# A change to a kernel

A Trainium2 kernel in raw Bass. Each change is traced through the code before it is run; then its result is given, and at the end why.

## The inputs

The reference program's inputs, by name, type and shape:

~~~text
x: float32 [64, 64, 512]
cond_1024: float32 [64, 256]
L0_cond_W3: float32 [256, 512]
L0_cond_b3: float32 [512]
L0_cond_W2: float32 [512, 512]
L0_cond_b2: float32 [512]
L0_ffn_W_base: float32 [512, 512]
L0_ffn_b_base: float32 [512]
L0_ffn_A_s: float32 [512, 16]
L0_ffn_B_s: float32 [16, 512]
L0_ffn_A_r: float32 [6, 512, 16]
L0_ffn_B_r: float32 [6, 16, 512]
L0_ffn_W_router: float32 [512, 6]
L0_ffn_b_router: float32 [6]
~~~

## The kernel

This version passes the check below. Parts that the changes do not touch are left out, as marked.

~~~python
import concourse.bass as bass
from concourse import mybir
from contextlib import ExitStack
def adaln_ffn(nc, x, cond, W3, b3, W2, b2, W_base, b_base, A_s, B_s, A_r, B_r, W_router, b_router, out):
    F32 = mybir.dt.float32
    F32R = mybir.dt.float32r
    ALU = mybir.AluOpType
    ACT = mybir.ActivationFunctionType
    AX = mybir.AxisListType
    P = 128
    B, N, D = x.shape
    Q = cond.shape[1]
    E, _, R = A_r.shape
    KC = D // P
    QC = Q // P
    TG = 512
    TT = TG // P
    BG = TG // N
    NG = B * N // TG
    S = 32
    NQ = P // S
    ONE = E
    SH = 16
    RO = 32
    WARM_LOAD, WARM_W3 = 9, 4
    assert ONE < SH and SH + R <= RO and RO + E * R == P and TT == KC and NG % 2 == 0 and NG >= 4
    x_groups = x.rearrange("b n d -> (b n) d").rearrange("(g t p) d -> g p t d", t=TT, p=P)
    x_quarters = x.rearrange("b n d -> (b n) d").rearrange("(g b i) (q f) -> g q i b f", b=TG // S, i=S, q=NQ)
    out_groups = out.rearrange("b n d -> (b n) d").rearrange("(g t p) d -> g p t d", t=TT, p=P)
    ctx = ExitStack()
    with ctx:
        def sb(name, shape, dt=F32):
            return ctx.enter_context(nc.sbuf_tensor(name, shape, dt))
        def bank(name):
            return ctx.enter_context(nc.psum_tensor(name, [P, 512], F32))
        def sem(name):
            return ctx.enter_context(nc.semaphore(name))
        edge = sb("edge", [P, 480])
        x_nat = [sb(f"x_nat{i}", [P, TT, D]) for i in range(2)]
        x_quart = [sb(f"x_quart{i}", [P, TG // S, KC * S]) for i in range(2)]
        xT = [sb(f"xT{i}", [P, TG]) for i in range(2)]
        out_nat = [sb(f"out_nat{i}", [P, TT, D]) for i in range(2)]
        x1_sum = sb("x1_sum", [P, KC, TG])
        x1_full = sb("x1_full", [P, KC, TG])
        x1_hi = [sb(f"x1_hi{i}", [P, KC, TG], F32R) for i in range(2)]
        x1_lo = [sb(f"x1_lo{i}", [P, KC, TG], F32R) for i in range(2)]
        y_hi = sb("y_hi", [P, KC, TG], F32R)
        y_lo = sb("y_lo", [P, KC, TG], F32R)
        h_sb = sb("h_sb", [P, TG])
        hw_full = sb("hw_full", [P, TG])
        hw_hi = sb("hw_hi", [P, TG], F32R)
        hw_lo = sb("hw_lo", [P, TG], F32R)
        W2_f = sb("W2_f", [P, KC, D])
        Wb_f = sb("Wb_f", [P, KC, D])
        Wd_f = sb("Wd_f", [P, KC, P])
        Wu_f = sb("Wu_f", [P, D])
        W2_hi = sb("W2_hi", [P, KC, D], F32R)
        W2_lo = sb("W2_lo", [P, KC, D], F32R)
        Wb_hi = sb("Wb_hi", [P, KC, D], F32R)
        Wb_lo = sb("Wb_lo", [P, KC, D], F32R)
# ... lines 61 to 68 left out
        vsum_head = sb("vsum_head", [P, KC, BG])
# ... lines 70 to 73 left out
        W3_sb = sb("W3_sb", [P, QC, D])
        cond_sb = sb("cond_sb", [B, Q])
        condT = sb("condT", [P, QC, B])
        qT = sb("qT", [P, KC, B])
        b3_sb = sb("b3_sb", [P, KC])
        b2_sb = sb("b2_sb", [P, KC])
        h_bias = sb("h_bias", [P, 1])
        ident = sb("ident", [P, P])
# ... lines 82 to 91 left out
        rden = sb("rden", [P, TT])
        w_full = sb("w_full", [P, TT, E])
        w_nat = sb("w_nat", [P, TT, S])
        w_pack = sb("w_pack", [P, TT, S], F32R)
        wT = sb("wT", [P, P])
        pick_one = sb("pick_one", [S, P])
        m2_ps = [bank(f"m2_ps{t}") for t in range(TT)]
        m1_ps = [bank(f"m1_ps{m}") for m in range(KC - 1)] + [m2_ps[2]]
        hT = bank("hT")
        q_ps = m1_ps
        head_ps = [m2_ps[0], m2_ps[1], m2_ps[3], hT]
        x_loaded = [sem(f"x_loaded{i}") for i in range(2)]
        head_loaded = [sem(f"head_loaded{t}") for t in range(TT)]
        head_turned = sem("head_turned")
        quart_loaded = [sem(f"quart_loaded{i}") for i in range(2)]
        stored = [sem(f"stored{i}") for i in range(2)]
        cond_loaded, W3_loaded, b3_loaded, b2_loaded = sem("cond_loaded"), sem("W3_loaded"), sem("b3_loaded"), sem("b2_loaded")
        W2_loaded = [sem(f"W2_loaded{c}") for c in range(KC)]
        Wb_loaded, Wd_loaded, Wu_loaded = sem("Wb_loaded"), sem("Wd_loaded"), sem("Wu_loaded")
        bias_loaded = sem("bias_loaded")
        idle_ready = sem("idle_ready")
        zeroed, ident_ready, const_ready = sem("zeroed"), sem("ident_ready"), sem("const_ready")
        bias_ready = sem("bias_ready")
        condT_done, condT_copied, q_done, qT_ready = sem("condT_done"), sem("condT_copied"), sem("q_done"), sem("qT_ready")
        W2_hi_ready, Wb_hi_ready, Wd_hi_ready, Wu_hi_ready = sem("W2_hi_ready"), sem("Wb_hi_ready"), sem("Wd_hi_ready"), sem("Wu_hi_ready")
        W2_lo_ready, Wb_lo_ready, Wd_lo_ready, Wu_lo_ready = sem("W2_lo_ready"), sem("Wb_lo_ready"), sem("Wd_lo_ready"), sem("Wu_lo_ready")
        vsum_head_ready = sem("vsum_head_ready")
        xT_ready, vsum_ready, x1_sum_ready, x1_full_ready = sem("xT_ready"), sem("vsum_ready"), sem("x1_sum_ready"), sem("x1_full_ready")
        x1_hi_ready, x1_lo_ready = sem("x1_hi_ready"), sem("x1_lo_ready")
        m1_done, y_full_ready, y_hi_ready, y_lo_ready = sem("m1_done"), sem("y_full_ready"), sem("y_hi_ready"), sem("y_lo_ready")
        h_done, h_ready = sem("h_done"), sem("h_ready")
# ... lines 123 to 128 left out
        GATE_STEPS = 9
        UP_TILES = (2, 0, 1, 3)
        block = ctx.enter_context(nc.Block())
        def per_batch(ap):
            return ap.rearrange("p (b n) -> p b n", n=N)
        def nth(g, par, unit):
            return (g + par) * (unit // 2)
        def turned(g, c):
            return KC * (g - 1) + c + 1
        def steps(eng, step):
            for g in range(3):
                step(g, g % 2)
            with eng.Fori(0, (NG - 4) // 2) as pair:
                for half in range(2):
                    step(pair * 2 + (3 + half), (3 + half) % 2)
            step(NG - 1, (NG - 1) % 2)
        def place(g):
            return tuple(isinstance(g, int) and g == n for n in (0, 1, NG - 1))
        def load_A_r(eng, chunks):
            for k in chunks:
                eng.dma_start(Wd_f[:, k, RO:P].rearrange("p (e r) -> p e r", r=R),
                              A_r[:, k * P:(k + 1) * P, :].rearrange("e p r -> p e r")).then_inc(Wd_loaded, 16)
        @block.sync
        def _(sp):
            def at(groups, g):
                if isinstance(g, int):
                    return groups[g]
                view = groups[bass.ds(g, 1)]
                return view.rearrange("a p t d -> (a p) t d") if len(view.shape) == 4 else \
                    view.rearrange("a q p t d -> (a q) p t d")
            def load_quarters(g, par):
                quarters = at(x_quarters, g)
                for q in range(NQ):
                    sp.dma_start(x_quart[par][q * S:(q + 1) * S, :, :], quarters[q]).then_inc(quart_loaded[par], 16)
            for t in range(TT):
                sp.dma_start(x_nat[0][:, t, :], x_groups[0][:, t, :]).then_inc(head_loaded[t], 16)
            sp.dma_start(W3_sb[:, :, :], W3.rearrange("(k p) d -> p k d", p=P)).then_inc(W3_loaded, 16)
            for c in range(KC):
                sp.dma_start(W2_f[:, c, :], W2.rearrange("(p c) n -> p c n", c=KC)[:, c, :]).then_inc(W2_loaded[c], 16)
            sp.dma_start(Wb_f[:, :, :], W_base.rearrange("(k p) d -> p k d", p=P)).then_inc(Wb_loaded, 16)
            sp.wait_ge(zeroed, 3)
            sp.dma_start(Wd_f[:, :, 0:E], W_router.rearrange("(k p) e -> p k e", p=P)).then_inc(Wd_loaded, 16)
            sp.dma_start(Wd_f[:, :, SH:SH + R], A_s.rearrange("(k p) r -> p k r", p=P)).then_inc(Wd_loaded, 16)
            load_A_r(sp, range(KC // 2, KC))
            load_quarters(1, 1)
            sp.dma_start(b2_sb[:, :], b2.rearrange("(k p) -> p k", p=P), allow_slow_non_contiguous=True).then_inc(b2_loaded, 16)
            sp.wait_ge(zeroed, 4)
            sp.dma_start(Wu_f[ONE:ONE + 1, :], b_base.rearrange("(a d) -> a d", a=1)).then_inc(Wu_loaded, 16)
            sp.dma_start(Wu_f[SH:SH + R, :], B_s).then_inc(Wu_loaded, 16)
            sp.dma_start(Wu_f[RO:P, :], B_r.rearrange("e r d -> (e r) d")).then_inc(Wu_loaded, 16)
            def store(g, par, added=(2, 3, 3, 4)):
                for t in range(TT):
                    sp.wait_ge(out_ready, TT * g + added[t])
                    sp.dma_start(at(out_groups, g)[:, t, :], out_nat[par][:, t, :]).then_inc(stored[par], 16)
            def step(g, par, first=False):
                if not (isinstance(g, int) and g + 2 >= NG):
                    if not first:
                        sp.wait_ge(xT_ready, turned(g, KC - 1))
                    load_quarters(g + 2, par)
                if not first:
                    store(g - 1, 1 - par)
                if not (isinstance(g, int) and g + 1 >= NG):
                    sp.dma_start(x_nat[1 - par][:, :, :], at(x_groups, g + 1)).then_inc(x_loaded[1 - par], 16)
                    sp.wait_ge(wT_ready, g + 1)
                    for q in range(NQ):
                        spread = wT[q * S:q * S + E, :].unsqueeze(1).to_broadcast([E, R, P])
                        sp.dma_start(gatesT[RO:P, q * P:(q + 1) * P], spread).then_inc(gates_spread, 16)
            step(0, 0, first=True)
            with sp.Fori(0, (NG - 4) // 2) as pair:
                for half in range(2):
                    step(pair * 2 + (1 + half), (1 + half) % 2)
            for g in range(NG - 3, NG):
                step(g, g % 2)
            store(NG - 1, (NG - 1) % 2, (1, 2, 3, 4))
            for par in range(2):
                sp.wait_ge(stored[par], 16 * TT * (NG // 2))
        @block.gpsimd
        def _(pool):
            nc.gpsimd.memset(ident[:, :], 0.0).then_inc(zeroed, 1)
            nc.gpsimd.memset(earlier[:, :, :], 1.0).then_inc(zeroed, 1)
            nc.gpsimd.memset(Wd_f[:, :, :], 0.0).then_inc(zeroed, 1)
            nc.gpsimd.memset(Wu_f[:, :], 0.0).then_inc(zeroed, 1)
            pool.wait_ge(zeroed, 2)
            nc.gpsimd.affine_select(out=ident[:, :], in_=ident[:, :], compare_op=ALU.not_equal, fill=1.0,
                                    base=0, pattern=[[-1, P]], channel_multiplier=1).then_inc(ident_ready, 1)
            nc.gpsimd.affine_select(out=earlier[:, :, :], in_=earlier[:, :, :], compare_op=ALU.is_gt, fill=0.0,
                                    base=0, pattern=[[1, E], [-1, E]], channel_multiplier=0).then_inc(const_ready, 1)
            nc.gpsimd.memset(w_pack[:, :, :].bitcast(F32), 0.0).then_inc(pick_step, 1)
            nc.gpsimd.memset(pick_one[:, :], 0.0).then_inc(pick_step, 1)
            nc.gpsimd.memset(w_nat[:, :, :], 0.0).then_inc(const_ready, 1)
            nc.gpsimd.memset(gatesT[0:RO, :], 1.0).then_inc(const_ready, 1)
            nc.gpsimd.memset(w_quads[:, :].bitcast(F32), 0.0).then_inc(const_ready, 1)
            pool.wait_ge(pick_step, 2)
            nc.gpsimd.memset(w_pack[:, :, 2 * E:2 * E + 1].bitcast(F32), 1.0).then_inc(const_ready, 1)
            experts = pick_one[:, RO:P].rearrange("p (e r) -> p e r", r=R)
            nc.gpsimd.affine_select(out=experts, in_=experts, compare_op=ALU.not_equal, fill=1.0,
                                    base=0, pattern=[[-1, E], [0, R]], channel_multiplier=1).then_inc(pick_step, 1)
            nc.gpsimd.affine_select(out=pick_one[:, 0:RO], in_=pick_one[:, 0:RO], compare_op=ALU.not_equal, fill=1.0,
                                    base=-2 * E, pattern=[[0, RO]], channel_multiplier=1).then_inc(pick_step, 1)
            pool.wait_ge(pick_step, 4)
            nc.gpsimd.affine_select(out=experts, in_=experts, compare_op=ALU.not_equal, fill=1.0,
                                    base=-E, pattern=[[-1, E], [0, R]], channel_multiplier=1).then_inc(pick_step, 1)
            def scale(g, c):
                n = KC * g + c
                pool.wait_ge(x1_sum_ready, n + 1)
                pool.wait_ge(x1_lo_ready, n + 1 - KC)
                nc.gpsimd.tensor_tensor(per_batch(x1_full[:, c, :]), per_batch(x1_sum[:, c, :]),
                                        qT[:, c, bass.ds(BG * g, BG)].unsqueeze(2).to_broadcast([P, BG, N]),
                                        ALU.mult).then_inc(x1_full_ready, 1)
            def W_rest(lo, full, hi, ready):
                nc.gpsimd.tensor_tensor(lo, full, hi.bitcast(F32), ALU.subtract).then_inc(ready, 1)
            for c in range(KC):
                pool.wait_ge(W2_hi_ready, c + 1)
                W_rest(W2_lo[:, c, :], W2_f[:, c, :], W2_hi[:, c, :], W2_lo_ready)
            pool.wait_ge(Wd_hi_ready, 1)
            W_rest(Wd_lo[:, :, :], Wd_f[:, :, :], Wd_hi[:, :, :], Wd_lo_ready)
            for k in range(KC):
                pool.wait_ge(Wb_hi_ready, k + 1)
                W_rest(Wb_lo[:, k, :], Wb_f[:, k, :], Wb_hi[:, k, :], Wb_lo_ready)
            scale(1, 0)
            scale(1, 1)
            pool.wait_ge(Wu_hi_ready, 1)
            W_rest(Wu_lo[:, :], Wu_f[:, :], Wu_hi[:, :], Wu_lo_ready)
            for c in range(2, KC):
                scale(1, c)
            with pool.Fori(2, NG) as g:
                for c in range(KC):
                    scale(g, c)
        @block.scalar
        def _(act):
            act.dma_start(cond_sb[:, :], cond).then_inc(cond_loaded, 16)
            act.dma_start(b3_sb[:, :], b3.rearrange("(p c) -> p c", c=KC)).then_inc(b3_loaded, 16)
            act.wait_ge(ident_ready, 1)
            nc.scalar.activation(h_bias[:, :], ident[:, ONE:ONE + 1], ACT.Copy).then_inc(bias_ready, 1)
            act.wait_ge(bias_ready, 1)
            act.dma_start(h_bias[0:E, :], b_router.rearrange("(e a) -> e a", a=1)).then_inc(bias_loaded, 16)
            def x1_split(g, par, c):
                act.wait_ge(x1_full_ready, KC * g + c + 1)
                nc.scalar.activation(x1_hi[par][:, c, :], x1_full[:, c, :], ACT.Copy).then_inc(x1_hi_ready, 1)
            def relu(g, m, first):
                n = KC * g + m
                act.wait_ge(m1_done, n + 1)
                nc.scalar.activation(y_hi[:, m, :], m1_ps[m][:, :], ACT.Relu,
                                     bias=b2_sb[:, m:m + 1]).then_inc(y_hi_ready, 1)
                nc.scalar.activation(m1_ps[m][:, :], m1_ps[m][:, :], ACT.Relu,
                                     bias=b2_sb[:, m:m + 1]).then_inc(y_full_ready, 1)
            act.wait_ge(condT_done, 1)
            nc.scalar.activation(condT[:, :, :], m1_ps[0][:, 0:QC * B].rearrange("p (k b) -> p k b", b=B), ACT.Copy).then_inc(condT_copied, 1)
            act.wait_ge(zeroed, 3)
            load_A_r(act, range(KC // 2))
            act.wait_ge(b3_loaded, 16)
            def q_relu(c):
                act.wait_ge(q_done, c + 1)
                nc.scalar.activation(qT[:, c, :], q_ps[c][:, 0:B], ACT.Relu,
                                     bias=b3_sb[:, c:c + 1]).then_inc(qT_ready, 1)
            def W2_split(c):
                act.wait_ge(W2_loaded[c], 16)
                nc.scalar.activation(W2_hi[:, c, :], W2_f[:, c, :], ACT.Copy).then_inc(W2_hi_ready, 1)
            def x1_split_head(c):
                act.wait_ge(x1_full_ready, c + 1)
                nc.scalar.activation(x1_hi[0][:, c, :], head_ps[c][:, :], ACT.Copy).then_inc(x1_hi_ready, 1)
            q_relu(0)
            W2_split(0)
            q_relu(1)
            x1_split_head(0)
            q_relu(2)
            x1_split_head(1)
            q_relu(3)
            W2_split(1)
            W2_split(2)
            x1_split_head(2)
            W2_split(3)
            act.wait_ge(Wd_loaded, 16 * (2 + KC))
            nc.scalar.activation(Wd_hi[:, :, :], Wd_f[:, :, :], ACT.Copy).then_inc(Wd_hi_ready, 1)
            x1_split_head(3)
            act.wait_ge(Wb_loaded, 16)
            for k in range(KC):
                nc.scalar.activation(Wb_hi[:, k, :], Wb_f[:, k, :], ACT.Copy).then_inc(Wb_hi_ready, 1)
            act.wait_ge(b2_loaded, 16)
            act.wait_ge(bias_loaded, 16)
            def pick_round():
                act.wait_ge(pick_step, 5)
                for q in range(NQ):
                    nc.scalar.activation(pick[q * S:(q + 1) * S, :], pick_one[:, :], ACT.Copy).then_inc(pick_ready, 1)
            def w_spread(g):
                act.wait_ge(wT_ready, NG)
                for q in range(NQ):
                    nc.scalar.activation(w_quads[q * S:(q + 1) * S, q * P:(q + 1) * P], wT[q * S:(q + 1) * S, :],
                                         ACT.Copy).then_inc(w_quads_ready, 1)
            def hw_split(toks, n):
                act.wait_ge(hw_ready, n)
                nc.scalar.activation(hw_hi[:, toks], hw_full[:, toks], ACT.Copy).then_inc(hw_hi_ready, 1)
            act.wait_ge(const_ready, 5)
            def step(g, par):
                first, second, last = place(g)
                def split(c):
                    if not last:
                        x1_split(g + 1, 1 - par, c)
                for m in range(KC):
                    relu(g, m, first)
                    if m == 0 and not first:
                        hw_split(slice(0, TG), g)
                    if not first and m >= (2 if second else 1):
                        split(m - (2 if second else 1))
                if first:
                    act.wait_ge(Wu_loaded, 48)
                    nc.scalar.activation(Wu_hi[:, :], Wu_f[:, :], ACT.Copy).then_inc(Wu_hi_ready, 1)
                    pick_round()
                act.wait_ge(h_done, g + 1)
                if not first:
                    act.wait_ge(logit_ready, g)
                for q in range(NQ):
                    nc.scalar.activation(h_head[q * S:(q + 1) * S, :], hT[0:S, q * P:(q + 1) * P], ACT.Identity,
                                         bias=h_bias[0:S, 0:1]).then_inc(h_head_ready, 1)
                if last:
                    nc.scalar.activation(h_sb[:, :], hT[:, :], ACT.Identity, bias=h_bias[:, 0:1]).then_inc(h_ready, 1)
                if first:
                    split(0)
                    split(1)
                if second:
                    split(2)
                act.wait_ge(logit_ready, g + 1)
                nc.scalar.activation(expo[:, :, :], logit[:, :, :], ACT.Exp).then_inc(expo_ready, 1)
                if first:
                    split(2)
                if last:
                    w_spread(g)
                split(3)
                if last:
                    hw_split(slice(0, TG // 2), g + 1)
                    hw_split(slice(TG // 2, TG), g + 2)
            steps(act, step)
        @block.vector
        def _(dve):
            nc.vector.memset(idle[:, :], 0.0).then_inc(idle_ready, 1)
            def turn_x(g, par, c):
                if c == 0:
                    dve.wait_ge(quart_loaded[par], nth(g, par, 16 * NQ))
                nc.vector.transpose(xT[c % 2][:, :], x_quart[par][:, :, :].rearrange("p b (i c) -> p c b i", c=KC)[:, c]).then_inc(xT_ready, 1)
            def sum_x(g, c):
                dve.wait_ge(xT_ready, turned(g, c))
                nc.vector.tensor_reduce(vsum[c % 2][:, :], per_batch(xT[c % 2][:, :]), AX.X,
                                        ALU.add).then_inc(vsum_ready, 1)
            def add_sum(g, c):
                dve.wait_ge(vsum_ready, turned(g, c))
                dve.wait_ge(x1_full_ready, KC * g + c + 1 - KC)
                nc.vector.scalar_tensor_tensor(
                    out=per_batch(x1_sum[:, c, :]), in0=per_batch(xT[c % 2][:, :]), scalar=float(N),
                    in1=vsum[c % 2][:, :].unsqueeze(2).to_broadcast([P, BG, N]),
                    op0=ALU.mult, op1=ALU.add).then_inc(x1_sum_ready, 1)
            def x1_rest(g, par, c):
                dve.wait_ge(x1_hi_ready, KC * g + c + 1)
                nc.vector.tensor_tensor(x1_lo[par][:, c, :], x1_full[:, c, :],
                                        x1_hi[par][:, c, :].bitcast(F32), ALU.subtract).then_inc(x1_lo_ready, 1)
            def y_rest(g, m):
                dve.wait_ge(y_full_ready, KC * g + m + 1)
                nc.vector.tensor_tensor(y_lo[:, m, :], m1_ps[m][:, :],
                                        y_hi[:, m, :].bitcast(F32), ALU.subtract).then_inc(y_lo_ready, 1)
            def sum_head(c):
                dve.wait_ge(head_turned, c + 1)
                nc.vector.tensor_reduce(vsum_head[:, c, :], per_batch(head_ps[c][:, :]), AX.X,
                                        ALU.add).then_inc(vsum_head_ready, 1)
                dve.wait_ge(vsum_head_ready, c + 1)
                nc.vector.scalar_tensor_tensor(
                    out=per_batch(head_ps[c][:, :]), in0=per_batch(head_ps[c][:, :]), scalar=float(N),
                    in1=vsum_head[:, c, :].unsqueeze(2).to_broadcast([P, BG, N]),
                    op0=ALU.mult, op1=ALU.add).then_inc(x1_sum_ready, 1)
            def scale_head(c):
                dve.wait_ge(qT_ready, c + 1)
                dve.wait_ge(x1_sum_ready, c + 1)
                nc.vector.tensor_tensor(per_batch(head_ps[c][:, :]), per_batch(head_ps[c][:, :]),
                                        qT[:, c, 0:BG].unsqueeze(2).to_broadcast([P, BG, N]),
                                        ALU.mult).then_inc(x1_full_ready, 1)
            def rest_head(c):
                dve.wait_ge(x1_hi_ready, c + 1)
                nc.vector.tensor_tensor(x1_lo[0][:, c, :], head_ps[c][:, :],
                                        x1_hi[0][:, c, :].bitcast(F32), ALU.subtract).then_inc(x1_lo_ready, 1)
            sum_head(0)
            sum_head(1)
            scale_head(0)
            scale_head(1)
            rest_head(0)
            sum_head(2)
            scale_head(2)
            rest_head(1)
            sum_head(3)
            scale_head(3)
            rest_head(2)
            rest_head(3)
            dve.wait_ge(const_ready, 5)
            def rank_experts(g):
                done = GATE_STEPS * g
                dve.wait_ge(h_head_ready, NQ * (g + 1))
                nc.vector.transpose(h_nat[:, :, :], h_head[:, :].rearrange("p (b i) -> p b i", i=S)).then_inc(gate_step, 1)
                dve.wait_ge(gate_step, done + 1)
                nc.vector.tensor_reduce(lmax[:, :], gate_logits, AX.X, ALU.max).then_inc(gate_step, 1)
                dve.wait_ge(gate_step, done + 2)
                nc.vector.tensor_tensor(logit[:, :, :], gate_logits,
                                        lmax[:, :].unsqueeze(2).to_broadcast([P, TT, E]),
                                        ALU.subtract).then_inc(logit_ready, 1)
                dve.wait_ge(logit_ready, g + 1)
                nc.vector.tensor_tensor(diff[:, :, :, :],
                                        logit[:, :, :].unsqueeze(2).to_broadcast([P, TT, E, E]),
                                        logit[:, :, :].unsqueeze(3).to_broadcast([P, TT, E, E]),
                                        ALU.subtract).then_inc(gate_step, 1)
                dve.wait_ge(gate_step, done + 3)
                flat = "p t e j -> p t (e j)"
                nc.vector.scalar_tensor_tensor(
                    out=tie[:, :, :, :].rearrange(flat), in0=diff[:, :, :, :].rearrange(flat), scalar=0.0,
                    in1=earlier[:, :, :].rearrange("p e j -> p (e j)").unsqueeze(1).to_broadcast([P, TT, E * E]),
                    op0=ALU.is_ge, op1=ALU.mult).then_inc(gate_step, 1)
                dve.wait_ge(gate_step, done + 4)
                nc.vector.scalar_tensor_tensor(
                    out=beats[:, :, :, :].rearrange(flat), in0=diff[:, :, :, :].rearrange(flat), scalar=0.0,
                    in1=tie[:, :, :, :].rearrange(flat), op0=ALU.is_gt, op1=ALU.max).then_inc(gate_step, 1)
                dve.wait_ge(gate_step, done + 5)
                nc.vector.tensor_reduce(rank[:, :, :], beats[:, :, :, :], AX.X, ALU.add).then_inc(gate_step, 1)
            def gates(g, last):
                done = GATE_STEPS * g
                dve.wait_ge(expo_ready, g + 1)
                nc.vector.tensor_reduce(den[:, :], expo[:, :, :], AX.X, ALU.add).then_inc(gate_step, 1)
                dve.wait_ge(gate_step, done + 7)
                nc.vector.scalar_tensor_tensor(out=expo_top[:, :, :], in0=rank[:, :, :], scalar=1.5,
# ... lines 452 to 467 left out
            def weigh(g):
                if not (isinstance(g, int) and g == 0):
                    dve.wait_ge(hw_hi_ready, g)
                dve.wait_ge(gates_spread, 16 * NQ * (g + 1))
                nc.vector.scalar_tensor_tensor(out=hw_full[:, :], in0=hT[:, :], scalar=h_bias[:, 0:1],
                                               in1=gatesT[:, :], op0=ALU.add, op1=ALU.mult).then_inc(hw_ready, 1)
            def weigh_last(toks):
                dve.wait_ge(hw_hi_ready, NG - 1)
                dve.wait_ge(h_ready, 1)
                dve.wait_ge(gates_done, 1)
                nc.vector.tensor_tensor(hw_full[:, toks], hT[:, toks], h_sb[:, toks], ALU.mult).then_inc(hw_ready, 1)
            def hw_rest(toks, n):
                dve.wait_ge(hw_hi_ready, n)
                nc.vector.tensor_tensor(hw_lo[:, toks], hw_full[:, toks], hw_hi[:, toks].bitcast(F32),
                                        ALU.subtract).then_inc(hw_lo_ready, 1)
# ... lines 483 to 496 left out
                def turn(*chunks):
                    for c in () if last else chunks:
                        turn_x(g + 1, 1 - par, c)
                def total(*chunks):
                    for c in () if last else chunks:
                        sum_x(g + 1, c)
                        add_sum(g + 1, c)
                def rest(*chunks):
                    for c in () if last else chunks:
                        x1_rest(g + 1, 1 - par, c)
                def weigh_before():
                    weigh(g - 1)
                def hw_rest_before():
                    hw_rest(slice(0, TG), g)
# ... lines 511 to 578 left out
        def _(pe):
            def keep_warm(n):
                for _ in range(n):
                    nc.tensor.matmul(m2_ps[2][:, :], idle[:, 0:P], idle[:, :], start=True, stop=True)
            pe.wait_ge(idle_ready, 1)
            keep_warm(WARM_LOAD)
            pe.wait_ge(ident_ready, 1)
            pe.wait_ge(cond_loaded, 16)
            for k in range(QC):
                last = nc.tensor.transpose(m1_ps[0][:, k * B:(k + 1) * B], cond_sb[:, k * P:(k + 1) * P], ident[0:B, 0:B])
            last.then_inc(condT_done, 1)
            for t in range(TT):
                pe.wait_ge(head_loaded[t], 16)
                for c in range(KC):
                    turn = nc.tensor.transpose(head_ps[c][:, t * P:(t + 1) * P],
                                               x_nat[0][:, t, :].rearrange("p (f c) -> p c f", c=KC)[:, c], ident[:, :])
                    if t == TT - 1:
                        turn.then_inc(head_turned, 1)
            keep_warm(WARM_W3)
            def product(psum, terms, start, stop):
                for i, (lhsT, rhs) in enumerate(terms):
                    mm = nc.tensor.matmul(psum, lhsT, rhs, start=start and i == 0,
                                          stop=stop and i == len(terms) - 1)
                return mm
            def m1(g, par, m):
                cols = slice(m * P, (m + 1) * P)
                if m == KC - 1:
                    pe.wait_ge(out_ready, TT * (g - 1) + 1)
                for k in range(KC):
                    if m == 0:
                        pe.wait_ge(x1_lo_ready, KC * g + k + 1)
                    mm = product(m1_ps[m][:, :], [(W2_hi[:, k, cols], x1_hi[par][:, k, :]),
                                                 (W2_hi[:, k, cols], x1_lo[par][:, k, :]),
                                                 (W2_lo[:, k, cols], x1_hi[par][:, k, :])], k == 0, k == KC - 1)
                mm.then_inc(m1_done, 1)
            def q(c):
                for k in range(QC):
                    mm = nc.tensor.matmul(q_ps[c][:, 0:B], W3_sb[:, k, :].rearrange("p (f c) -> p c f", c=KC)[:, c],
                                          condT[:, k, :], start=(k == 0), stop=(k == QC - 1))
                mm.then_inc(q_done, 1)
            def m1_first():
                def chunk(m, k, W, x1):
                    return nc.tensor.matmul(m1_ps[m][:, :], W[:, k, m * P:(m + 1) * P], x1[0][:, k, :],
                                            start=k == 0 and W is W2_hi and x1 is x1_hi,
                                            stop=k == KC - 1 and x1 is x1_lo)
                for k in range(KC // 2):
                    pe.wait_ge(x1_hi_ready, k + 1)
                    pe.wait_ge(W2_hi_ready, k + 1)
                    for m in range(KC):
                        if k == 0:
                            pe.wait_ge(qT_ready, m + 1)
                        chunk(m, k, W2_hi, x1_hi)
                    pe.wait_ge(W2_lo_ready, k + 1)
                    for m in range(KC):
                        chunk(m, k, W2_lo, x1_hi)
                    pe.wait_ge(x1_lo_ready, k + 1)
                    for m in range(KC):
                        chunk(m, k, W2_hi, x1_lo)
                for tiles in ((0, 1), (2, 3)):
                    for k in range(KC // 2, KC):
                        pe.wait_ge(x1_hi_ready, k + 1)
                        pe.wait_ge(W2_lo_ready, k + 1)
                        for m in tiles:
                            chunk(m, k, W2_hi, x1_hi)
                            chunk(m, k, W2_lo, x1_hi)
                            pe.wait_ge(x1_lo_ready, k + 1)
                            last = chunk(m, k, W2_hi, x1_lo)
                            if k == KC - 1:
                                last.then_inc(m1_done, 1)
            def h(g, k, first):
                if k == 0 and first:
                    pe.wait_ge(Wd_lo_ready, 1)
                elif k == 0:
                    pe.wait_ge(hw_ready, g)
                pe.wait_ge(y_hi_ready, KC * g + k + 1)
                product(hT[:, :], [(Wd_hi[:, k, :], y_hi[:, k, :]),
                                   (Wd_lo[:, k, :], y_hi[:, k, :])], k == 0, False)
                pe.wait_ge(y_lo_ready, KC * g + k + 1)
                mm = product(hT[:, :], [(Wd_hi[:, k, :], y_lo[:, k, :])], False, k == KC - 1)
                if k == KC - 1:
                    mm.then_inc(h_done, 1)
            def m2(t, k, first):
                toks = slice(t * P, (t + 1) * P)
                if first and t == 0:
                    pe.wait_ge(Wb_lo_ready, k + 1)
                product(m2_ps[t][:, :], [(y_hi[:, k, toks], Wb_hi[:, k, :]),
                                        (y_hi[:, k, toks], Wb_lo[:, k, :]),
                                        (y_lo[:, k, toks], Wb_hi[:, k, :])], k == 0, False)
            def up(tiles, n):
                for i, t in enumerate(tiles):
                    toks = slice(t * P, (t + 1) * P)
                    if i == 0:
                        pe.wait_ge(hw_hi_ready, n)
                    product(m2_ps[t][:, :], [(hw_hi[:, toks], Wu_hi[:, :]),
                                            (hw_hi[:, toks], Wu_lo[:, :])], False, False)
                    if i == 0:
                        pe.wait_ge(hw_lo_ready, n)
                    product(m2_ps[t][:, :], [(hw_lo[:, toks], Wu_hi[:, :])], False, True).then_inc(m2_done, 1)
            def expand():
                pe.wait_ge(pick_ready, NQ)
                pe.wait_ge(h_ready, 1)
                pe.wait_ge(w_quads_ready, NQ)
                nc.tensor.matmul(hT[:, :], pick[:, :], w_quads[:, :], start=True, stop=True).then_inc(gates_done, 1)
            pe.wait_ge(W3_loaded, 16)
            pe.wait_ge(condT_copied, 1)
            for c in range(KC):
                q(c)
            def step(g, par):
                first, second, last = place(g)
                if first:
                    m1_first()
                else:
                    for m in range(KC - 1):
                        m1(g, par, m)
                    up(UP_TILES, g)
                    m1(g, par, KC - 1)
                for k in range(KC - 1):
                    h(g, k, first)
                    if first:
                        m2(0, k, first)
                if not first:
                    pe.wait_ge(out_ready, TT * (g - 1) + 2)
                    m2(0, 0, first)
                    m2(0, 1, first)
                h(g, KC - 1, first)
                if not first:
                    m2(0, 2, first)
                m2(0, 3, first)
                if not first:
                    pe.wait_ge(out_ready, TT * g)
                others = [(t, k) for t in range(1, TT) for k in range(KC)]
                if not last:
                    for t, k in others:
                        m2(t, k, first)
                    if first:
                        pe.wait_ge(Wu_lo_ready, 1)
                else:
                    for t, k in others[:-3]:
                        m2(t, k, first)
                    expand()
                    for t, k in others[-3:]:
                        m2(t, k, first)
                    up(range(TT // 2), g + 1)
                    up(range(TT // 2, TT), g + 2)
            steps(pe, step)
_INS = ['x', 'cond_1024', 'L0_cond_W3', 'L0_cond_b3', 'L0_cond_W2', 'L0_cond_b2', 'L0_ffn_W_base', 'L0_ffn_b_base',
        'L0_ffn_A_s', 'L0_ffn_B_s', 'L0_ffn_A_r', 'L0_ffn_B_r', 'L0_ffn_W_router', 'L0_ffn_b_router']
_OUTS = [((64, 64, 512), 'float32')]
def kernel(**inputs):
# ... lines 728 to 733 left out
    for name in _INS:
        a = _np.ascontiguousarray(inputs[name])
        arrays[f"in_{name}_dram"] = a
        args.append(nc.dram_tensor(f"in_{name}_dram", a.shape, _mybir.dt.from_np(a.dtype), kind="ExternalInput").ap())
    for i, (shape, dtype) in enumerate(_OUTS):
        dt = _mybir.dt.from_np(_np.dtype(dtype))
        args.append(nc.dram_tensor(f"out_{i}_dram", shape, dt, kind="ExternalOutput").ap())
# ... lines 741 to 744 left out
~~~

## The check

Each version is built for the chip and then run in the instruction-level simulator with its race detector on. The run must end, and the outputs must be finite and agree with the reference within bounds. A version can fail by a data race, a semaphore race, a deadlock, NaN or inf, wrong values, a read of memory that it has not written, or a refusal by the build. The simulator fills memory that was never written with NaN and refuses most reads of bytes that still belong to an earlier tile.

## Change 1, to the kernel above

~~~diff
--- before.py
+++ after.py
@@ -22,7 +22,7 @@
     ONE = E
     SH = 16
     RO = 32
-    WARM_LOAD, WARM_W3 = 9, 4
+    WARM_LOAD, WARM_COND, WARM_SUM = 7, 1, 4
     assert ONE < SH and SH + R <= RO and RO + E * R == P and TT == KC and NG % 2 == 0 and NG >= 4
     x_groups = x.rearrange("b n d -> (b n) d").rearrange("(g t p) d -> g p t d", t=TT, p=P)
     x_quarters = x.rearrange("b n d -> (b n) d").rearrange("(g b i) (q f) -> g q i b f", b=TG // S, i=S, q=NQ)
@@ -43,6 +43,7 @@
         x1_sum = sb("x1_sum", [P, KC, TG])
         x1_full = sb("x1_full", [P, KC, TG])
         x1_hi = [sb(f"x1_hi{i}", [P, KC, TG], F32R) for i in range(2)]
+        q_nat = x1_full[0:B, 0, :].rearrange("b (c f) -> b c f", c=KC)
         x1_lo = [sb(f"x1_lo{i}", [P, KC, TG], F32R) for i in range(2)]
         y_hi = sb("y_hi", [P, KC, TG], F32R)
         y_lo = sb("y_lo", [P, KC, TG], F32R)
@@ -98,7 +99,7 @@
         m2_ps = [bank(f"m2_ps{t}") for t in range(TT)]
         m1_ps = [bank(f"m1_ps{m}") for m in range(KC - 1)] + [m2_ps[2]]
         hT = bank("hT")
-        q_ps = m1_ps
+        q_ps, qT_ps = m1_ps[1], m1_ps[2]
         head_ps = [m2_ps[0], m2_ps[1], m2_ps[3], hT]
         x_loaded = [sem(f"x_loaded{i}") for i in range(2)]
         head_loaded = [sem(f"head_loaded{t}") for t in range(TT)]
@@ -113,6 +114,7 @@
         zeroed, ident_ready, const_ready = sem("zeroed"), sem("ident_ready"), sem("const_ready")
         bias_ready = sem("bias_ready")
         condT_done, condT_copied, q_done, qT_ready = sem("condT_done"), sem("condT_copied"), sem("q_done"), sem("qT_ready")
+        q_copied, q_turned, half_sum_ready = sem("q_copied"), sem("q_turned"), sem("half_sum_ready")
         W2_hi_ready, Wb_hi_ready, Wd_hi_ready, Wu_hi_ready = sem("W2_hi_ready"), sem("Wb_hi_ready"), sem("Wd_hi_ready"), sem("Wu_hi_ready")
         W2_lo_ready, Wb_lo_ready, Wd_lo_ready, Wu_lo_ready = sem("W2_lo_ready"), sem("Wb_lo_ready"), sem("Wd_lo_ready"), sem("Wu_lo_ready")
         vsum_head_ready = sem("vsum_head_ready")
@@ -160,18 +162,18 @@
                 quarters = at(x_quarters, g)
                 for q in range(NQ):
                     sp.dma_start(x_quart[par][q * S:(q + 1) * S, :, :], quarters[q]).then_inc(quart_loaded[par], 16)
+            for k in range(QC):
+                sp.dma_start(W3_sb[:, k, :], W3[k * P:(k + 1) * P, :]).then_inc(W3_loaded, 16)
             for t in range(TT):
                 sp.dma_start(x_nat[0][:, t, :], x_groups[0][:, t, :]).then_inc(head_loaded[t], 16)
-            sp.dma_start(W3_sb[:, :, :], W3.rearrange("(k p) d -> p k d", p=P)).then_inc(W3_loaded, 16)
             for c in range(KC):
                 sp.dma_start(W2_f[:, c, :], W2.rearrange("(p c) n -> p c n", c=KC)[:, c, :]).then_inc(W2_loaded[c], 16)
             sp.dma_start(Wb_f[:, :, :], W_base.rearrange("(k p) d -> p k d", p=P)).then_inc(Wb_loaded, 16)
             sp.wait_ge(zeroed, 3)
             sp.dma_start(Wd_f[:, :, 0:E], W_router.rearrange("(k p) e -> p k e", p=P)).then_inc(Wd_loaded, 16)
             sp.dma_start(Wd_f[:, :, SH:SH + R], A_s.rearrange("(k p) r -> p k r", p=P)).then_inc(Wd_loaded, 16)
-            load_A_r(sp, range(KC // 2, KC))
+            load_A_r(sp, range(KC))
             load_quarters(1, 1)
-            sp.dma_start(b2_sb[:, :], b2.rearrange("(k p) -> p k", p=P), allow_slow_non_contiguous=True).then_inc(b2_loaded, 16)
             sp.wait_ge(zeroed, 4)
             sp.dma_start(Wu_f[ONE:ONE + 1, :], b_base.rearrange("(a d) -> a d", a=1)).then_inc(Wu_loaded, 16)
             sp.dma_start(Wu_f[SH:SH + R, :], B_s).then_inc(Wu_loaded, 16)
@@ -240,11 +242,15 @@
             for c in range(KC):
                 pool.wait_ge(W2_hi_ready, c + 1)
                 W_rest(W2_lo[:, c, :], W2_f[:, c, :], W2_hi[:, c, :], W2_lo_ready)
+            def Wb_rest(k):
+                pool.wait_ge(Wb_hi_ready, k + 1)
+                W_rest(Wb_lo[:, k, :], Wb_f[:, k, :], Wb_hi[:, k, :], Wb_lo_ready)
+            Wb_rest(0)
+            Wb_rest(1)
             pool.wait_ge(Wd_hi_ready, 1)
             W_rest(Wd_lo[:, :, :], Wd_f[:, :, :], Wd_hi[:, :, :], Wd_lo_ready)
-            for k in range(KC):
-                pool.wait_ge(Wb_hi_ready, k + 1)
-                W_rest(Wb_lo[:, k, :], Wb_f[:, k, :], Wb_hi[:, k, :], Wb_lo_ready)
+            Wb_rest(2)
+            Wb_rest(3)
             scale(1, 0)
             scale(1, 1)
             pool.wait_ge(Wu_hi_ready, 1)
@@ -258,6 +264,7 @@
         def _(act):
             act.dma_start(cond_sb[:, :], cond).then_inc(cond_loaded, 16)
             act.dma_start(b3_sb[:, :], b3.rearrange("(p c) -> p c", c=KC)).then_inc(b3_loaded, 16)
+            act.dma_start(b2_sb[:, :], b2.rearrange("(k p) -> p k", p=P), allow_slow_non_contiguous=True).then_inc(b2_loaded, 16)
             act.wait_ge(ident_ready, 1)
             nc.scalar.activation(h_bias[:, :], ident[:, ONE:ONE + 1], ACT.Copy).then_inc(bias_ready, 1)
             act.wait_ge(bias_ready, 1)
@@ -274,12 +281,10 @@
                                      bias=b2_sb[:, m:m + 1]).then_inc(y_full_ready, 1)
             act.wait_ge(condT_done, 1)
             nc.scalar.activation(condT[:, :, :], m1_ps[0][:, 0:QC * B].rearrange("p (k b) -> p k b", b=B), ACT.Copy).then_inc(condT_copied, 1)
-            act.wait_ge(zeroed, 3)
-            load_A_r(act, range(KC // 2))
             act.wait_ge(b3_loaded, 16)
             def q_relu(c):
-                act.wait_ge(q_done, c + 1)
-                nc.scalar.activation(qT[:, c, :], q_ps[c][:, 0:B], ACT.Relu,
+                act.wait_ge(q_turned, c + 1)
+                nc.scalar.activation(qT[:, c, :], qT_ps[:, c * B:(c + 1) * B], ACT.Relu,
                                      bias=b3_sb[:, c:c + 1]).then_inc(qT_ready, 1)
             def W2_split(c):
                 act.wait_ge(W2_loaded[c], 16)
@@ -287,23 +292,24 @@
             def x1_split_head(c):
                 act.wait_ge(x1_full_ready, c + 1)
                 nc.scalar.activation(x1_hi[0][:, c, :], head_ps[c][:, :], ACT.Copy).then_inc(x1_hi_ready, 1)
-            q_relu(0)
+            def Wb_split(k):
+                nc.scalar.activation(Wb_hi[:, k, :], Wb_f[:, k, :], ACT.Copy).then_inc(Wb_hi_ready, 1)
+            for c in range(KC):
+                q_relu(c)
             W2_split(0)
-            q_relu(1)
             x1_split_head(0)
-            q_relu(2)
+            for c in range(1, KC):
+                W2_split(c)
             x1_split_head(1)
-            q_relu(3)
-            W2_split(1)
-            W2_split(2)
+            act.wait_ge(Wb_loaded, 16)
+            Wb_split(0)
+            Wb_split(1)
             x1_split_head(2)
-            W2_split(3)
+            Wb_split(2)
+            Wb_split(3)
             act.wait_ge(Wd_loaded, 16 * (2 + KC))
             nc.scalar.activation(Wd_hi[:, :, :], Wd_f[:, :, :], ACT.Copy).then_inc(Wd_hi_ready, 1)
             x1_split_head(3)
-            act.wait_ge(Wb_loaded, 16)
-            for k in range(KC):
-                nc.scalar.activation(Wb_hi[:, k, :], Wb_f[:, k, :], ACT.Copy).then_inc(Wb_hi_ready, 1)
             act.wait_ge(b2_loaded, 16)
             act.wait_ge(bias_loaded, 16)
             def pick_round():
@@ -384,17 +390,23 @@
                 dve.wait_ge(y_full_ready, KC * g + m + 1)
                 nc.vector.tensor_tensor(y_lo[:, m, :], m1_ps[m][:, :],
                                         y_hi[:, m, :].bitcast(F32), ALU.subtract).then_inc(y_lo_ready, 1)
-            def sum_head(c):
-                dve.wait_ge(head_turned, c + 1)
-                nc.vector.tensor_reduce(vsum_head[:, c, :], per_batch(head_ps[c][:, :]), AX.X,
+            def q_copy(chunks):
+                dve.wait_ge(q_done, 1)
+                nc.vector.tensor_copy(q_nat[:, chunks, :],
+                                      q_ps[0:B, :].rearrange("b (f c) -> b c f", c=KC)[:, chunks]).then_inc(q_copied, 1)
+            def sum_head(c, half, n):
+                toks, some = slice(half * (TG // 2), (half + 1) * (TG // 2)), slice(half * (BG // 2), (half + 1) * (BG // 2))
+                dve.wait_ge(head_turned, KC * half + c + 1)
+                nc.vector.tensor_reduce(vsum_head[:, c, some], per_batch(head_ps[c][:, toks]), AX.X,
                                         ALU.add).then_inc(vsum_head_ready, 1)
-                dve.wait_ge(vsum_head_ready, c + 1)
+                dve.wait_ge(vsum_head_ready, n)
                 nc.vector.scalar_tensor_tensor(
-                    out=per_batch(head_ps[c][:, :]), in0=per_batch(head_ps[c][:, :]), scalar=float(N),
-                    in1=vsum_head[:, c, :].unsqueeze(2).to_broadcast([P, BG, N]),
-                    op0=ALU.mult, op1=ALU.add).then_inc(x1_sum_ready, 1)
+                    out=per_batch(head_ps[c][:, toks]), in0=per_batch(head_ps[c][:, toks]), scalar=float(N),
+                    in1=vsum_head[:, c, some].unsqueeze(2).to_broadcast([P, BG // 2, N]),
+                    op0=ALU.mult, op1=ALU.add).then_inc(half_sum_ready if half == 0 else x1_sum_ready, 1)
             def scale_head(c):
                 dve.wait_ge(qT_ready, c + 1)
+                dve.wait_ge(half_sum_ready, c + 1)
                 dve.wait_ge(x1_sum_ready, c + 1)
                 nc.vector.tensor_tensor(per_batch(head_ps[c][:, :]), per_batch(head_ps[c][:, :]),
                                         qT[:, c, 0:BG].unsqueeze(2).to_broadcast([P, BG, N]),
@@ -403,17 +415,23 @@
                 dve.wait_ge(x1_hi_ready, c + 1)
                 nc.vector.tensor_tensor(x1_lo[0][:, c, :], head_ps[c][:, :],
                                         x1_hi[0][:, c, :].bitcast(F32), ALU.subtract).then_inc(x1_lo_ready, 1)
-            sum_head(0)
-            sum_head(1)
+            q_copy(slice(0, 1))
+            q_copy(slice(1, KC))
+            sum_head(0, 0, 1)
+            sum_head(1, 0, 2)
+            sum_head(0, 1, 3)
             scale_head(0)
+            sum_head(1, 1, 4)
+            rest_head(0)
             scale_head(1)
-            rest_head(0)
-            sum_head(2)
+            sum_head(2, 0, 5)
+            sum_head(2, 1, 6)
+            rest_head(1)
             scale_head(2)
-            rest_head(1)
-            sum_head(3)
+            sum_head(3, 0, 7)
+            sum_head(3, 1, 8)
+            rest_head(2)
             scale_head(3)
-            rest_head(2)
             rest_head(3)
             dve.wait_ge(const_ready, 5)
             def rank_experts(g):
@@ -587,14 +605,26 @@
             for k in range(QC):
                 last = nc.tensor.transpose(m1_ps[0][:, k * B:(k + 1) * B], cond_sb[:, k * P:(k + 1) * P], ident[0:B, 0:B])
             last.then_inc(condT_done, 1)
-            for t in range(TT):
-                pe.wait_ge(head_loaded[t], 16)
-                for c in range(KC):
-                    turn = nc.tensor.transpose(head_ps[c][:, t * P:(t + 1) * P],
-                                               x_nat[0][:, t, :].rearrange("p (f c) -> p c f", c=KC)[:, c], ident[:, :])
-                    if t == TT - 1:
-                        turn.then_inc(head_turned, 1)
-            keep_warm(WARM_W3)
+            def turn_head(tiles):
+                for t in tiles:
+                    pe.wait_ge(head_loaded[t], 16)
+                    for c in range(KC):
+                        turn = nc.tensor.transpose(head_ps[c][:, t * P:(t + 1) * P],
+                                                   x_nat[0][:, t, :].rearrange("p (f c) -> p c f", c=KC)[:, c], ident[:, :])
+                        if t % 2 == 1:
+                            turn.then_inc(head_turned, 1)
+            keep_warm(WARM_COND)
+            pe.wait_ge(condT_copied, 1)
+            for k in range(QC):
+                pe.wait_ge(W3_loaded, 16 * (k + 1))
+                q = nc.tensor.matmul(q_ps[0:B, :], condT[:, k, :], W3_sb[:, k, :], start=(k == 0), stop=(k == QC - 1))
+            q.then_inc(q_done, 1)
+            turn_head(range(TT // 2))
+            for c in range(KC):
+                pe.wait_ge(q_copied, min(c + 1, 2))
+                nc.tensor.transpose(qT_ps[:, c * B:(c + 1) * B], q_nat[:, c, :], ident[0:B, 0:B]).then_inc(q_turned, 1)
+            turn_head(range(TT // 2, TT))
+            keep_warm(WARM_SUM)
             def product(psum, terms, start, stop):
                 for i, (lhsT, rhs) in enumerate(terms):
                     mm = nc.tensor.matmul(psum, lhsT, rhs, start=start and i == 0,
@@ -611,22 +641,17 @@
                                                  (W2_hi[:, k, cols], x1_lo[par][:, k, :]),
                                                  (W2_lo[:, k, cols], x1_hi[par][:, k, :])], k == 0, k == KC - 1)
                 mm.then_inc(m1_done, 1)
-            def q(c):
-                for k in range(QC):
-                    mm = nc.tensor.matmul(q_ps[c][:, 0:B], W3_sb[:, k, :].rearrange("p (f c) -> p c f", c=KC)[:, c],
-                                          condT[:, k, :], start=(k == 0), stop=(k == QC - 1))
-                mm.then_inc(q_done, 1)
             def m1_first():
                 def chunk(m, k, W, x1):
                     return nc.tensor.matmul(m1_ps[m][:, :], W[:, k, m * P:(m + 1) * P], x1[0][:, k, :],
                                             start=k == 0 and W is W2_hi and x1 is x1_hi,
                                             stop=k == KC - 1 and x1 is x1_lo)
-                for k in range(KC // 2):
+                for k in range(KC - 1):
                     pe.wait_ge(x1_hi_ready, k + 1)
                     pe.wait_ge(W2_hi_ready, k + 1)
                     for m in range(KC):
-                        if k == 0:
-                            pe.wait_ge(qT_ready, m + 1)
+                        if k == 0 and m == 2:
+                            pe.wait_ge(qT_ready, KC)
                         chunk(m, k, W2_hi, x1_hi)
                     pe.wait_ge(W2_lo_ready, k + 1)
                     for m in range(KC):
@@ -634,17 +659,14 @@
                     pe.wait_ge(x1_lo_ready, k + 1)
                     for m in range(KC):
                         chunk(m, k, W2_hi, x1_lo)
-                for tiles in ((0, 1), (2, 3)):
-                    for k in range(KC // 2, KC):
-                        pe.wait_ge(x1_hi_ready, k + 1)
-                        pe.wait_ge(W2_lo_ready, k + 1)
-                        for m in tiles:
-                            chunk(m, k, W2_hi, x1_hi)
-                            chunk(m, k, W2_lo, x1_hi)
-                            pe.wait_ge(x1_lo_ready, k + 1)
-                            last = chunk(m, k, W2_hi, x1_lo)
-                            if k == KC - 1:
-                                last.then_inc(m1_done, 1)
+                k = KC - 1
+                pe.wait_ge(x1_hi_ready, k + 1)
+                pe.wait_ge(W2_lo_ready, k + 1)
+                for m in range(KC):
+                    chunk(m, k, W2_hi, x1_hi)
+                    chunk(m, k, W2_lo, x1_hi)
+                    pe.wait_ge(x1_lo_ready, k + 1)
+                    chunk(m, k, W2_hi, x1_lo).then_inc(m1_done, 1)
             def h(g, k, first):
                 if k == 0 and first:
                     pe.wait_ge(Wd_lo_ready, 1)
@@ -679,10 +701,6 @@
                 pe.wait_ge(h_ready, 1)
                 pe.wait_ge(w_quads_ready, NQ)
                 nc.tensor.matmul(hT[:, :], pick[:, :], w_quads[:, :], start=True, stop=True).then_inc(gates_done, 1)
-            pe.wait_ge(W3_loaded, 16)
-            pe.wait_ge(condT_copied, 1)
-            for c in range(KC):
-                q(c)
             def step(g, par):
                 first, second, last = place(g)
                 if first:
~~~

### Trace

1. The diff, hunk by hunk.
- Constants: WARM_LOAD 9 to 7, WARM_W3 replaced by WARM_COND 1 and WARM_SUM 4.
- `q_nat` is a view of `x1_full[0:B, 0, :]`.
- `q_ps`, `qT_ps` become `m1_ps[1]`, `m1_ps[2]`. New semaphores: q_copied, q_turned, half_sum_ready.
- SP: W3 arrives in QC DMAs, all on `W3_loaded`, ahead of x. SP issues all four A_r loads; b2 moves to ACT.
- Pool: Wb_lo 0 and 1 come before Wd_lo.
- ACT: `q_relu` reads `qT_ps`; the splits are reordered.
- DVE: `q_copy`; `sum_head` works by halves of 256 tokens; new order.
- PE: `turn_head` in two parts, q as one [B, 512] product, then four transposes into `qT_ps`.
- `m1_first`: three k trips, then k=3; the old `q(c)` and its waits are removed.

2. Shapes. x is (64, 64, 512), so B=64, N=64, D=512, KC=4, TG=512, BG=8, NG=8. The input is named cond_1024, which points to Q=1024 and QC=8. The new W3 copies write `W3_sb[:, k, :]`, [128, 512] each, for k=0..7.

3. Does each W3 wait name its own copy? SP issues `sp.dma_start(W3_sb[:, k, :], W3[k * P:(k + 1) * P, :]).then_inc(W3_loaded, 16)` eight times with no wait between. PE runs `pe.wait_ge(W3_loaded, 16 * (k + 1))` before the matmul on chunk k: 16 at k=0, 64 at k=3, 128 at k=7. Per the Trainium skill's DMA page, a DMA's 16 comes as separate increments from engines that finish independently, and with two DMAs in flight on one semaphore the wait can be filled by the later one's early completions. For example, 15 engines finished with chunk 0 and one of those also with chunk 1 give 16, while one engine's share of chunk 0 has not landed. Only the wait for 128 is a full total.

4. Does something else close it? `condT_copied` orders only condT. Being on one SP queue does not make a count of 16 on `W3_loaded` mean that the first copy is complete. No other wait on W3 precedes the matmuls, since the former `pe.wait_ge(W3_loaded, 16)` went with the single DMA. The intermediate waits remain open: different increments can meet them, and the read of `W3_sb[:, 0, :]` is not truly ordered either.

5. Do other partial waits of this kind explain it away? Head tiles use `head_loaded[t]` and W2 chunks use `W2_loaded[c]`, one semaphore each. `Wd_loaded` is awaited at 16*6=96, which is all of two plus four copies. `Wu_loaded` is awaited at 48, all three. `quart_loaded` is awaited per full batch of four. Only W3 is awaited partway with its later copies in flight.

6. q product. Output `q_ps[0:B, :]` is 64 partitions by 512 fp32, one bank; condT[:, k, :] is [128, 64]. Start on k=0 and stop on k=7: legal. `q_copy` waits q_done 1 and reads column f*4+c into q_nat[b, c, f], so the transpose gives qT[f, c, b], matching b3's "(p c)" layout. q_copied waits are 1, 2, 2, 2, which cover chunk 0 and then chunks 1 to 3.

7. The q_nat alias. Pool's first write of `x1_full[:, 0, :]` is scale(1, 0), behind x1_sum_ready 5. DVE reaches that after scale_head(3), which waited for qT_ready 4, hence for all four transposes. The alias closes.

8. `qT_ps` bank. PE writes columns c*64..c*64+63 and increments q_turned; ACT reads chunk 0 after q_turned 1 while PE may write chunk 1 in the same bank and partitions. Nothing makes PE wait. The Trainium skill's PSUM page says a TensorE write beside a ScalarE read in one bank and quadrant collides even at disjoint columns. The old code put each q(c) in its own bank. This is a second hazard.

9. Head banks. `head_turned` gets 4 increments at t=1 and 4 at t=3, so KC*half+c+1 names the right transpose. But sum_head(0, 0, 1) reads and writes `head_ps[0][:, 0:256]` after head_turned 1, while PE proceeds to `turn_head(range(TT // 2, TT))` into columns 256..511 of that bank. PE's only wait on DVE there is q_copied, which precedes sum_head. The bytes are disjoint, the bank is shared: a possible collision of the same kind.

10. DVE counts. vsum_head_ready waits run 1..8 in program order. half_sum_ready reaches c+1 before each scale_head(c), and so does x1_sum_ready, since second halves run in the order c=0, 1, 2, 3. x1_sum_ready still totals 4, so later constants hold. The halves cover 4 batches each, 256 = 4*64.

11. Deadlock. ACT waits for q_turned, which needs q_copied, which needs q_done: no ACT work stands behind it except the finished condT copy. rest_head(0) needs x1_split_head(0), which needs scale_head(0), earlier on DVE. rest_head(1) and rest_head(2) follow likewise. Pool's Wb_rest(0) and Wb_rest(1) need Wb_split, which ACT issues before Wd_hi. No cycle appears.

12. m1_first. m=0 overwrites the condT bank after condT_copied; m=1 overwrites q_ps after q_copied 2; m=2 waits qT_ready 4; m=3 uses `m2_ps[2]`, used only by warming. Start flags occur once per bank at k=0; m1_done still rises to 4. b2's move keeps its wait of 16. The left-out parts add_x, gates, kernel and step do not bear on these lines.

13. Ranking. The W3 waits come first in PE's stream, before any head half or qT transpose, and the shared count is present on every schedule. The bank overlaps of steps 8 and 9 come later and depend on timing or on a detector's ordering. The forecast is a semaphore race on `W3_loaded`, with a PSUM bank conflict as the next most likely report.

Verdict before the run: it fails with a semaphore race (chance of passing: 12 in 100).

### Result

The version failed with a semaphore race.

~~~text
SemaphoreRace: PE (I-1323) waits for semaphore $112 W3_loaded >= 16, which can be met by SP (I-52) (incremented it to 16) and also by SP (I-53) (incremented it to 32): on hardware the wait may pass after either.
~~~

## Trying a fix

Steps 3 and 4 found this fault. PE's `W3_loaded >= 16` belongs to chunk k=0, and SP's I-52 and I-53 both raise that count. One semaphore per chunk makes every 16 a full total and keeps PE's chunked start.

~~~diff
--- before.py
+++ after.py
@@ -107,5 +107,6 @@
         quart_loaded = [sem(f"quart_loaded{i}") for i in range(2)]
         stored = [sem(f"stored{i}") for i in range(2)]
-        cond_loaded, W3_loaded, b3_loaded, b2_loaded = sem("cond_loaded"), sem("W3_loaded"), sem("b3_loaded"), sem("b2_loaded")
+        cond_loaded, b3_loaded, b2_loaded = sem("cond_loaded"), sem("b3_loaded"), sem("b2_loaded")
+        W3_loaded = [sem(f"W3_loaded{k}") for k in range(QC)]
         W2_loaded = [sem(f"W2_loaded{c}") for c in range(KC)]
         Wb_loaded, Wd_loaded, Wu_loaded = sem("Wb_loaded"), sem("Wd_loaded"), sem("Wu_loaded")
@@ -164,5 +165,5 @@
                     sp.dma_start(x_quart[par][q * S:(q + 1) * S, :, :], quarters[q]).then_inc(quart_loaded[par], 16)
             for k in range(QC):
-                sp.dma_start(W3_sb[:, k, :], W3[k * P:(k + 1) * P, :]).then_inc(W3_loaded, 16)
+                sp.dma_start(W3_sb[:, k, :], W3[k * P:(k + 1) * P, :]).then_inc(W3_loaded[k], 16)
             for t in range(TT):
                 sp.dma_start(x_nat[0][:, t, :], x_groups[0][:, t, :]).then_inc(head_loaded[t], 16)
@@ -617,5 +618,5 @@
             pe.wait_ge(condT_copied, 1)
             for k in range(QC):
-                pe.wait_ge(W3_loaded, 16 * (k + 1))
+                pe.wait_ge(W3_loaded[k], 16)
                 q = nc.tensor.matmul(q_ps[0:B, :], condT[:, k, :], W3_sb[:, k, :], start=(k == 0), stop=(k == QC - 1))
             q.then_inc(q_done, 1)
~~~

Each `W3_loaded[k]` is raised by one DMA only, so a wait for 16 means that its whole chunk has landed. With QC likely 8, seven more semaphores are needed, which should fit. The patch leaves the bank overlaps of steps 8 and 9, on disjoint bytes of `qT_ps` and `head_ps`; a check that works by bank would report them next. The printed byte orderings and counts otherwise close, so a pass is likely. Chance of passing: 80 in 100.

The patched version failed with a data race.

~~~text
PsumBankConflict: PSUM bank conflict (core 0): DVE READ(m2_ps0) and the earlier PE WRITE(m2_ps0) both use PSUM bank 0, partitions 0-31, and nothing orders them: the earlier instruction is PE instruction #29 and engine DVE is only synchronized with PE instructions through #17. Two engines may not access one 2048-byte PSUM bank within the same 32-partition quadrant at the same time, reads included and whether or not their bytes overlap (here partitions 0-127 on PE and 0-127 on DVE): the bank is one single-ported RAM per partition and the hardware does not arbitrate. On trn2 the NEFF runs to completion and NRT reports TRAINIUM_NC_ERROR_TYPE_PSUM_COLLISION (NRT_EXEC_COMPLETED_WITH_ERR, code 1004), a colliding read can return corrupted data and a colliding Activation or DVE write is mostly dropped; measured for every pairing of a PE write, an Activation read or write and a DVE read or write in one block, clean across quadrants and across banks. Order the two with a semaphore wait, or put them on different banks. (neuron-cc's scheduler fences such pairs, in a pass concourse does not run; T
~~~

### A second try, on top of the first

The `W3_loaded` fault is gone, and the bank fault of step 9, which it hid, now shows. PE #29 writes and DVE reads bank `m2_ps0`, which is `head_ps[0]`. `sum_head(0, 0, 1)` waits for `head_turned` 1, the t=1 transpose, so DVE knows PE only through #17. PE's `turn_head(range(TT // 2, TT))` then writes the other columns of that bank. The message is cut at its end. PE has to wait for `half_sum_ready` c+1 before its t=2 write into bank c. In DVE's present order that deadlocks: `sum_head(2, 0, 5)` stands behind `sum_head(0, 1, 3)`, which needs t=3. So the four first halves go first. Step 8's `qT_ps` has the same slip; ACT must wait for all KC transposes.

~~~diff
--- before.py
+++ after.py
@@ -285,5 +285,5 @@
             act.wait_ge(b3_loaded, 16)
             def q_relu(c):
-                act.wait_ge(q_turned, c + 1)
+                act.wait_ge(q_turned, KC)
                 nc.scalar.activation(qT[:, c, :], qT_ps[:, c * B:(c + 1) * B], ACT.Relu,
                                      bias=b3_sb[:, c:c + 1]).then_inc(qT_ready, 1)
@@ -419,16 +419,14 @@
             q_copy(slice(0, 1))
             q_copy(slice(1, KC))
-            sum_head(0, 0, 1)
-            sum_head(1, 0, 2)
-            sum_head(0, 1, 3)
+            for c in range(KC):
+                sum_head(c, 0, c + 1)
+            sum_head(0, 1, 5)
             scale_head(0)
-            sum_head(1, 1, 4)
+            sum_head(1, 1, 6)
             rest_head(0)
             scale_head(1)
-            sum_head(2, 0, 5)
-            sum_head(2, 1, 6)
+            sum_head(2, 1, 7)
             rest_head(1)
             scale_head(2)
-            sum_head(3, 0, 7)
             sum_head(3, 1, 8)
             rest_head(2)
@@ -611,4 +609,6 @@
                     pe.wait_ge(head_loaded[t], 16)
                     for c in range(KC):
+                        if t == TT // 2:
+                            pe.wait_ge(half_sum_ready, c + 1)
                         turn = nc.tensor.transpose(head_ps[c][:, t * P:(t + 1) * P],
                                                    x_nat[0][:, t, :].rearrange("p (f c) -> p c f", c=KC)[:, c], ident[:, :])
~~~

PE enters bank c again only after DVE's first-half sum there, and DVE returns after PE's t=3 write. The first halves need only t=0 and t=1, so no cycle arises. ACT reads `qT_ps` after PE's last transpose, and `m1_first` rewrites it after `qT_ready` 4. The `vsum_head_ready` waits still run 1 to 8. What remains is a bank pair in left-out lines or a miscounted wait; both seem unlikely. Chance of passing: 88 in 100.

The patched version passed the check.

The pass confirms both repairs together: the shared W3 count and the bank overlaps on `head_ps` and `qT_ps`. The `q_turned` wait for KC was not tested alone, and the patched version was not run on a chip. The first try took QC as likely 8. If the second message counts PE's matmuls and transposes from 1, its #17 is the t=1 transpose into `head_ps[0]` and its #29 is the t=3 one, which fits QC=2 and thus one more semaphore, not seven. It cures the faults by ordering. It gives up PE's second-half transposes beside DVE's first-half sums in one bank, and ACT's `q_relu(0)` beside the later q transposes.

## Why change 1 failed

The deciding rule is on the Trainium skill's DMA page: the engines of a DMA finish independently, so only a full total names finished copies, and copies in flight together that are awaited separately need a semaphore each. Before change 1, one W3 copy and one wait for its full 16 protected the reads. By that page the matmul on a chip could read part of a chunk before it lands (not run).

The second rule is on that skill's PSUM page: two engines may not access one bank in the same 32-partition quadrant at once, even at disjoint columns. Before the change, `head_turned` rose only at `t == TT - 1`, after PE's last transpose into the bank, and each `q(c)` had its own bank. Half-bank sums removed the first protection and the shared `qT_ps` the second. On a chip such an overlap raises an error and can corrupt data.

The trace in hindsight. The forecast of a semaphore race was right. Step 3 decided it, and step 5 rightly set W3 apart from the other load semaphores. Step 2 takes QC=8 from the input name, a guess that the race does not need; the numbers of the second message fit QC=2, and with it the full total of step 3 would be 32, not 128. Step 9 named the second fault: the first try's run reported `m2_ps0`, which is `head_ps[0]`, so step 13's ranking of a bank conflict as next also held. Step 9 called it only possible, but no order stood between the two engines. Step 8's overlap on `qT_ps` appeared in no message; the patched version orders it as well, with the wait for KC.

To carry over. When one DMA is split into several that are in flight together so that a consumer can start early, check whether they share a semaphore: a wait below the full total does not name a particular copy, so each copy awaited separately needs its own. When PSUM work is split so that a reader can start early, check the bank as well as the bytes: the writer of the other part needs an order, another bank or another 32-partition quadrant.
